# Layer-0 main loop trip layout for all engines, and the TensorE averaging step of the in-loop group-norm statistics

A Trainium2 kernel in raw Bass, reviewed for correctness before it was run.

## The reference

~~~python
import numpy as np
import jax
import jax.numpy as jnp
def _softmax(x, axis=-1):
    return jax.nn.softmax(x, axis=axis)
def _gelu(x):
    return jax.nn.gelu(x, approximate=True)
def _silu(x):
    return jax.nn.silu(x)
def _sigmoid(x):
    return jax.nn.sigmoid(x)
def _layernorm(x, axis=-1, eps=1e-5):
    m = jnp.mean(x, axis=axis, keepdims=True)
    v = jnp.var(x, axis=axis, keepdims=True)
    return (x - m) / jnp.sqrt(v + eps)
def _scatter_add(tgt, idx, src, axis=0):
    return tgt.at[idx].add(src)
def _segment_sum(src, seg, n):
    return jax.ops.segment_sum(src, seg, n)
kernel_name = 'mk_conv_preact_d2_conv_nchw64_c01b0d'
def setup_inputs(seed: int = 0):
    np.random.seed(seed)
    _w = jnp.asarray
    def _rec_inputs():
        import jax
        import jax.numpy as jnp
        _gk = jax.random.key(seed)
        x = -0.0003929 + 0.9999 * jax.random.normal(jax.random.fold_in(_gk, 1), (4, 64, 256, 256), jnp.float32)
        return x
    x = _rec_inputs()
    def _L0_conv_setup():
        import jax, jax.numpy as jnp
        import numpy as np
        PATCH = 8
        def _to_patches(t):
            b, c, H, W = t.shape
            t = t.reshape(b, c, H // PATCH, PATCH, W // PATCH, PATCH)
            return t.transpose(0, 1, 2, 4, 3, 5)
        def _from_patches(t):
            b, c, h, w, p1, p2 = t.shape
            return t.transpose(0, 1, 2, 4, 3, 5).reshape(b, c, h * p1, w * p2)
        key = jax.random.key(seed)
        ks = jax.random.split(key, 8)
        dim = 64
        hid = dim * 6
        x = jax.random.normal(ks[0], (4, dim, 256, 256), dtype=jnp.float32)
        w_hidden = jax.random.normal(ks[1], (hid, dim), dtype=jnp.float32) * 0.05
        b_hidden = jax.random.normal(ks[2], (hid,), dtype=jnp.float32) * 0.02
        w_dw = jax.random.normal(ks[3], (hid, 3, 3), dtype=jnp.float32) * 0.1
        b_dw = jax.random.normal(ks[4], (hid,), dtype=jnp.float32) * 0.02
        w_proj = jax.random.normal(ks[5], (dim, dim * 2), dtype=jnp.float32) * 0.05
        b_proj = jax.random.normal(ks[6], (dim,), dtype=jnp.float32) * 0.02
        ln_w = jnp.ones((dim * 2,), dtype=jnp.float32)
        ln_b = jnp.zeros((dim * 2,), dtype=jnp.float32)
        return {'x': x, 'w_hidden': w_hidden, 'b_hidden': b_hidden, 'w_dw': w_dw, 'b_dw': b_dw, 'w_proj': w_proj, 'b_proj': b_proj, 'ln_w': ln_w, 'ln_b': ln_b}
    _L0_conv_all = _L0_conv_setup()
    _L0_conv_in = {k: v for k, v in _L0_conv_all.items() if k in ('w_hidden', 'b_hidden', 'w_dw', 'b_dw', 'w_proj', 'b_proj', 'ln_w', 'ln_b', )}
    del _L0_conv_all
    def _L1_conv_setup():
        import jax, jax.numpy as jnp
        import numpy as np
        BN_EPS = 1e-05
        def _involution(x, w_reduce, b_reduce, bn_gamma, bn_beta, w_span, b_span):
            B, C, H, W = x.shape
            xp = jnp.pad(x, ((0, 0), (0, 0), (1, 1), (1, 1)))
            patches = jnp.stack([xp[:, :, i:i + H, j:j + W] for i in range(3) for j in range(3)], axis=2)
            r = jnp.einsum('oc,bchw->bohw', w_reduce, x) + b_reduce[None, :, None, None]
            mu = r.mean(axis=(0, 2, 3), keepdims=True)
            var = r.var(axis=(0, 2, 3), keepdims=True)
            rn = (r - mu) * jax.lax.rsqrt(var + BN_EPS)
            rn = jax.nn.relu(rn * bn_gamma[None, :, None, None] + bn_beta[None, :, None, None])
            kern = jnp.einsum('kc,bchw->bkhw', w_span, rn) + b_span[None, :, None, None]
            return jnp.einsum('bkhw,bckhw->bchw', kern, patches)
        key = jax.random.key(seed)
        ks = jax.random.split(key, 4)
        B, C, H, W = (8, 64, 128, 128)
        return {'x': jax.random.normal(ks[0], (B, C, H, W), jnp.float32), 'w_reduce': jax.random.normal(ks[1], (C, C), jnp.float32) * 0.05, 'b_reduce': jnp.zeros((C,), jnp.float32), 'bn_gamma': jnp.ones((C,), jnp.float32), 'bn_beta': jnp.zeros((C,), jnp.float32), 'w_span': jax.random.normal(ks[2], (9, C), jnp.float32) * 0.05, 'b_span': jnp.zeros((9,), jnp.float32), 'w_conv2': jax.random.normal(ks[3], (C, C, 3, 3), jnp.float32) * 0.02, 'b_conv2': jnp.zeros((C,), jnp.float32)}
    _L1_conv_all = _L1_conv_setup()
    _L1_conv_in = {k: v for k, v in _L1_conv_all.items() if k in ('w_reduce', 'b_reduce', 'bn_gamma', 'bn_beta', 'w_span', 'b_span', 'w_conv2', 'b_conv2', )}
    del _L1_conv_all
    return {
        "x": x,
        "L0_conv_w_hidden": _L0_conv_in["w_hidden"],
        "L0_conv_b_hidden": _L0_conv_in["b_hidden"],
        "L0_conv_w_dw": _L0_conv_in["w_dw"],
        "L0_conv_b_dw": _L0_conv_in["b_dw"],
        "L0_conv_w_proj": _L0_conv_in["w_proj"],
        "L0_conv_b_proj": _L0_conv_in["b_proj"],
        "L0_conv_ln_w": _L0_conv_in["ln_w"],
        "L0_conv_ln_b": _L0_conv_in["ln_b"],
        "L1_conv_w_reduce": _L1_conv_in["w_reduce"],
        "L1_conv_b_reduce": _L1_conv_in["b_reduce"],
        "L1_conv_bn_gamma": _L1_conv_in["bn_gamma"],
        "L1_conv_bn_beta": _L1_conv_in["bn_beta"],
        "L1_conv_w_span": _L1_conv_in["w_span"],
        "L1_conv_b_span": _L1_conv_in["b_span"],
        "L1_conv_w_conv2": _L1_conv_in["w_conv2"],
        "L1_conv_b_conv2": _L1_conv_in["b_conv2"],
    }
def reference(x, L0_conv_w_hidden, L0_conv_b_hidden, L0_conv_w_dw, L0_conv_b_dw, L0_conv_w_proj, L0_conv_b_proj, L0_conv_ln_w, L0_conv_ln_b, L1_conv_w_reduce, L1_conv_b_reduce, L1_conv_bn_gamma, L1_conv_bn_beta, L1_conv_w_span, L1_conv_b_span, L1_conv_w_conv2, L1_conv_b_conv2):
    import jax
    import jax.numpy as jnp
    def _L0_conv_ref(x, w_hidden, b_hidden, w_dw, b_dw, w_proj, b_proj, ln_w, ln_b):
        import jax, jax.numpy as jnp
        import numpy as np
        PATCH = 8
        def _to_patches(t):
            b, c, H, W = t.shape
            t = t.reshape(b, c, H // PATCH, PATCH, W // PATCH, PATCH)
            return t.transpose(0, 1, 2, 4, 3, 5)
        def _from_patches(t):
            b, c, h, w, p1, p2 = t.shape
            return t.transpose(0, 1, 2, 4, 3, 5).reshape(b, c, h * p1, w * p2)
        hidden = jnp.einsum('bchw,oc->bohw', x, w_hidden) + b_hidden[None, :, None, None]
        hid = hidden.shape[1]
        hidden = jax.lax.conv_general_dilated(hidden, w_dw[:, None, :, :], window_strides=(1, 1), padding='SAME', feature_group_count=hid, dimension_numbers=('NCHW', 'OIHW', 'NCHW')) + b_dw[None, :, None, None]
        q, k, v = jnp.split(hidden, 3, axis=1)
        q_fft = jnp.fft.rfft2(_to_patches(q))
        k_fft = jnp.fft.rfft2(_to_patches(k))
        out = jnp.fft.irfft2(q_fft * k_fft, s=(PATCH, PATCH))
        out = _from_patches(out).astype(x.dtype)
        mu = jnp.mean(out, axis=1, keepdims=True)
        var = jnp.var(out, axis=1, keepdims=True)
        out = (out - mu) / jnp.sqrt(var + 1e-05) * ln_w[None, :, None, None] + ln_b[None, :, None, None]
        output = v * out
        return jnp.einsum('bchw,oc->bohw', output, w_proj) + b_proj[None, :, None, None]
    def _L1_conv_ref(x, w_reduce, b_reduce, bn_gamma, bn_beta, w_span, b_span, w_conv2, b_conv2):
        import jax, jax.numpy as jnp
        import numpy as np
        BN_EPS = 1e-05
        def _involution(x, w_reduce, b_reduce, bn_gamma, bn_beta, w_span, b_span):
            B, C, H, W = x.shape
            xp = jnp.pad(x, ((0, 0), (0, 0), (1, 1), (1, 1)))
            patches = jnp.stack([xp[:, :, i:i + H, j:j + W] for i in range(3) for j in range(3)], axis=2)
            r = jnp.einsum('oc,bchw->bohw', w_reduce, x) + b_reduce[None, :, None, None]
            mu = r.mean(axis=(0, 2, 3), keepdims=True)
            var = r.var(axis=(0, 2, 3), keepdims=True)
            rn = (r - mu) * jax.lax.rsqrt(var + BN_EPS)
            rn = jax.nn.relu(rn * bn_gamma[None, :, None, None] + bn_beta[None, :, None, None])
            kern = jnp.einsum('kc,bchw->bkhw', w_span, rn) + b_span[None, :, None, None]
            return jnp.einsum('bkhw,bckhw->bchw', kern, patches)
        z = jax.nn.softplus(_involution(x, w_reduce, b_reduce, bn_gamma, bn_beta, w_span, b_span))
        y = jax.lax.conv_general_dilated(z, w_conv2, window_strides=(1, 1), padding=((1, 1), (1, 1)))
        y = y + b_conv2[None, :, None, None]
        return jax.nn.softplus(y)
    def _gn(v, G=32, eps=1e-5):
        B_, C_, H_, W_ = v.shape
        g = v.reshape(B_, G, C_ // G, H_, W_)
        m = jnp.mean(g, axis=(2, 3, 4), keepdims=True)
        s = jnp.var(g, axis=(2, 3, 4), keepdims=True)
        return ((g - m) / jnp.sqrt(s + eps)).reshape(v.shape)
    def _ln_c(v, eps=1e-6):
        m = jnp.mean(v, axis=1, keepdims=True)
        s = jnp.var(v, axis=1, keepdims=True)
        return (v - m) / jnp.sqrt(s + eps)
    def _ln_t(v, eps=1e-5):
        m = jnp.mean(v, axis=-1, keepdims=True)
        s = jnp.var(v, axis=-1, keepdims=True)
        return (v - m) / jnp.sqrt(s + eps)
    def _to_tokens(v):
        B_, C_, H_, W_ = v.shape
        return v.reshape(B_, C_, H_ * W_).transpose(0, 2, 1)
    def _from_tokens(t, like):
        B_, C_, H_, W_ = like.shape
        return t.transpose(0, 2, 1).reshape(B_, C_, H_, W_)
    x = x + _L0_conv_ref(_gn(x), L0_conv_w_hidden, L0_conv_b_hidden, L0_conv_w_dw, L0_conv_b_dw, L0_conv_w_proj, L0_conv_b_proj, L0_conv_ln_w, L0_conv_ln_b)
    x = x + _L1_conv_ref(_gn(x), L1_conv_w_reduce, L1_conv_b_reduce, L1_conv_bn_gamma, L1_conv_bn_beta, L1_conv_w_span, L1_conv_b_span, L1_conv_w_conv2, L1_conv_b_conv2)
    return x
_drawn_inputs = setup_inputs
def setup_inputs(seed=0):
    import zlib
    import numpy as np
    out = dict(_drawn_inputs(seed))
    spreads = {'L0_conv_ln_w': (1.0, 0.6),
     'L0_conv_ln_b': (0.0, 0.8),
     'L1_conv_b_reduce': (0.0, 0.8),
     'L1_conv_bn_gamma': (1.0, 0.6),
     'L1_conv_bn_beta': (0.0, 0.8),
     'L1_conv_b_span': (0.0, 0.479),
     'L1_conv_b_conv2': (0.0, 0.1)}
    factors = {'L0_conv_b_hidden': 8.0, 'L0_conv_b_proj': 3.08}
    for name, (base, spread) in spreads.items():
        noise = np.random.default_rng([zlib.crc32(name.encode()), seed]).standard_normal(out[name].shape)
        drawn = base * np.exp(spread * noise) if base else spread * noise
        out[name] = jnp.asarray(drawn.astype(out[name].dtype))
    for name, factor in factors.items():
        out[name] = (out[name] * factor).astype(out[name].dtype)
    return out
~~~

## The kernel before

This version passed the check below.

Parts that the change does not touch are left out, as marked.

~~~python
from contextlib import ExitStack
import numpy as np
import concourse.bass as bass
from concourse import mybir
ALU = mybir.AluOpType
ACT = mybir.ActivationFunctionType
AX_X = mybir.AxisListType.X
F32 = mybir.dt.float32
F16 = mybir.dt.float16
BF16 = mybir.dt.bfloat16
EXP_AND_LN = 6
RMAX = bass.bass_isa.ReduceOp.max
P = 128
C = 64
W = 256
WP = W + 2
PATCH = 8
R = 8
KQ = 4 * C
KV = KQ + P
XTRA = 9
GN_EPS = 1e-5
LN_EPS = 1e-5
BN_EPS = 1e-5
WSCALE = 256.0
GCOL = 64
ORDER = [0, 2, 1, 3]
TAPS = [(dr, dc) for dr in (-1, 0, 1) for dc in (-1, 0, 1)]
def strips_of_layer1(strips):
    return (strips + 1 + 3) // 4 * 4
def build_program(nc, A, NI, S):
    NS = NI * S
    ROWS = NS * R
    NG = NS * 4
    NB = NS // 2
    N1 = strips_of_layer1(NS)
    Y1R = R * (N1 + 2) + 10
    y1 = nc.dram_tensor("y1_scratch", (C, Y1R, W), F32, kind="Internal").ap()
    v_rows = nc.dram_tensor("v_rows_scratch", (11, P), F32, kind="Internal").ap()
    k_stack = nc.dram_tensor("k_stack_scratch", (2, 4, 32, 3, 256), BF16, kind="Internal").ap()
    y1_by_parity = y1.rearrange("c (r two) w -> c two r w", two=2)
    out_by_parity = A["out"].rearrange("c (r two) w -> c two r w", two=2)
    with ExitStack() as ctx:
        def sb(name, shape, dt=F32):
            return ctx.enter_context(nc.sbuf_tensor(name, shape, dt))
        def sem(name):
            return ctx.enter_context(nc.semaphore(name))
        bank_pair = [ctx.enter_context(nc.psum_tensor(f"banks{i}", [P, 2, 512], F32)) for i in range(4)]
        bank = [bank_pair[i // 2][:, i % 2, :] for i in range(8)]
        gn_scale = sb("gn_scale", [P, 2, NI])
        gn_bias = sb("gn_bias", [P, 2, NI])
        pair_avg = sb("pair_avg", [P, P])
        bn_alpha = sb("bn_alpha", [P, 1])
        bn_shift = sb("bn_shift", [P, 1])
# ... lines 55 to 77 left out
        with ExitStack() as ph:
            def tsb(name, shape, dt=F32):
                return ph.enter_context(nc.sbuf_tensor(name, shape, dt))
# ... lines 81 to 99 left out
            loaded = ph.enter_context(nc.semaphore("weights_loaded"))
            step = ph.enter_context(nc.semaphore("weight_step"))
            maxed = ph.enter_context(nc.semaphore("weight_max"))
            zeroed = ph.enter_context(nc.semaphore("zeros_made"))
            stored = ph.enter_context(nc.semaphore("zeros_stored"))
            turned = ph.enter_context(nc.semaphore("v_rows_turned"))
            v_loaded = ph.enter_context(nc.semaphore("v_rows_loaded"))
            transforms_loaded = ph.enter_context(nc.semaphore("transforms_loaded"))
            v_cleared = ph.enter_context(nc.semaphore("v_rows_cleared"))
            blk = ph.enter_context(nc.Block())
            loads = [(wh[:, 0:KQ], "wh"), (w_dw[:, :, 0:KQ], "w_dw"), (bh[:, 0:KQ], "b_hidden_rows"),
                     (bdw[:, 0:KQ], "w_dw_rows"), (bd[:, 0:KQ], "b_dw_rows"),
                     (b_sel[:], "b_sel"), (ln_wb[:], "ln_wb"), (proj_w[:], "w_projT"),
                     (wh[0:C, KQ:KV], "v_hiddenT"), (wh[C:P, KQ:KV], "v_hiddenT"),
                     (mean_w[:], "mean_w"), (b_proj[:], "b_proj"), (y_shift[:], "conv_b"), (tab0[:], "tab0"), (pair_avg[:], "pair_avg"),
                     (tap_w[:], "v_vecs")]
            @blk.sync
            def _(sp):
                with nc.allow_non_contiguous_dma(reason="eleven short rows, once"):
                    sp.dma_start(v_rows.rearrange("k p -> p k"), A["v_vecs"]).then_inc(turned, 16)
                for dst, name in loads:
                    sp.dma_start(dst, A[name]).then_inc(loaded, 16)
                with nc.allow_non_contiguous_dma(reason="short rows of the transforms, once"):
                    for part in range(2):
                        for half in range(2):
# ... lines 125 to 240 left out
        def group_norm_params(blk_sems, v, layer, mv, tmp, i0, i1, averages):
            step, asked, answered, count = blk_sems
            images = slice(i0, i1)
            def then(ins):
                count[0] += 1
# ... lines 246 to 265 left out
        IT = NB // NI
        LEAD = 2 if NI > 1 else 0
        with ExitStack() as ph:
            CH = 2 * R
            NC = (IT + LEAD) // 2
            NST = CH * W // 512
            xc = ph.enter_context(nc.sbuf_tensor("xc", [P, 2, CH * W], F32))
            mv = ph.enter_context(nc.sbuf_tensor("mv", [P, 1, 2], F32))
            tmp = ph.enter_context(nc.sbuf_tensor("tmp", [P, 3, 1], F32))
            loaded = [ph.enter_context(nc.semaphore(f"chunk_loaded{i}")) for i in range(2)]
            used = ph.enter_context(nc.semaphore("chunk_used"))
            step = ph.enter_context(nc.semaphore("gn0_step"))
            asked = ph.enter_context(nc.semaphore("gn0_asked"))
            answered = ph.enter_context(nc.semaphore("gn0_answered"))
# ... lines 280 to 290 left out
            def _(v):
# ... lines 292 to 297 left out
                v.wait_ge(used, NC)
                v.bn_aggr(mv[:, 0, :], x_stats[:, 0:IT, :].rearrange("p a k -> p (a k)")).then_inc(step, 1)
                v.wait_ge(step, 1)
                then = group_norm_params((step, asked, answered, [1]), v, 0, mv, tmp, 0, 1, bank[0])
# ... lines 302 to 307 left out
            def _(pe):
                pe.wait_ge(asked, 1)
                pe.matmul(bank[0][:, 0:2], pair_avg[:], tmp[:, 0:2, :].rearrange("p a i -> p (a i)"),
                          start=True, stop=True).then_inc(answered, 1)
        y_stats = sb("y_stats", [P, NS * 2, 6])
        with ExitStack() as ph:
            def tsb(name, shape, dt=F32):
                return ph.enter_context(nc.sbuf_tensor(name, shape, dt))
            def tsem(name):
                return ph.enter_context(nc.semaphore(name))
            SL = R + 3
            SLP = R + 4
# ... lines 320 to 352 left out
            par_ready = tsem("par_ready")
            xn_made = tsem("xn_made")
            xn_masked = tsem("xn_masked")
            hi_made = tsem("hi_made")
            below_copied = tsem("below_copied")
            low_made = tsem("low_made")
            stacks_ready = tsem("stacks_ready")
            qk_conv = tsem("qk_conv")
            qk_copied = tsem("qk_copied")
            v_conv = tsem("v_conv")
            v_copied = tsem("v_copied")
            v_hidden = tsem("v_hidden")
            v_begun = tsem("v_begun")
            v_tapped = tsem("v_tapped")
            k_freq = tsem("k_freq")
            k_swapped = tsem("k_swapped")
            q_copied = tsem("q_copied")
            q_im_ready = tsem("q_im_ready")
            k_read = tsem("k_read")
            u_made = tsem("u_made")
            u_step = tsem("u_step")
            u_summed = tsem("u_summed")
            means_ready = tsem("means_ready")
            u_ready = tsem("u_ready")
            inv_done = tsem("inv_done")
            sq_ready = tsem("sq_ready")
            w_ready = tsem("w_ready")
            var_done = tsem("var_done")
            log_ready = tsem("log0_ready")
            rs_ready = tsem("rs_ready")
            fin_done = tsem("fin_done")
            fin_read = tsem("fin_read")
            fin_step = tsem("fin_step")
            pair_ready = tsem("pair_ready")
            y_stored = [tsem(f"y_stored{b}") for b in range(2)]
            xs_loaded = tsem("xs_loaded")
            xs_read = tsem("xs_read")
            gn_step = tsem("gn0_next_step")
            gn_asked = tsem("gn0_next_asked")
            gn_answered = tsem("gn0_next_answered")
            blk = ph.enter_context(nc.Block())
            b_qk, b_f, b_v, b_y, b_o, b_var = (bank[0], bank[1]), (bank[2], bank[3]), bank[4], bank[5], bank[6], bank[7]
            freq = bank_pair[1][:].rearrange("p a (t c) -> p (a t) c", c=KQ)
            b_q, b_k = freq[:, :, 0:P], freq[:, :, P:KQ]
            by_block = lambda t: t.rearrange("p (g c) -> p g c", c=P)
            hidden_v = bank_pair[2][:].rearrange("p a n -> p (a n)")[:, 182:842].rearrange("p (c r) -> p c r", r=R + 2)
            by_column = lambda t: t.rearrange("p (c r) -> p c r", r=R)
            def run(eng, body, tail=None):
                body(0, True, NI > 1, None, False)
                start = 1
                for n in range(1, NI):
                    with eng.Fori(start, n * IT - 2) as i:
                        body(i, False, True, None, False)
                    with eng.Fori(n * IT - 2, n * IT - 1) as i:
                        body(i, False, n < NI - 1, n, False)
                    start = n * IT - 1
                with eng.Fori(start, NB - 1) as i:
                    body(i, False, False, None, False)
                with eng.Fori(NB - 1, NB) as i:
                    body(i, False, False, None, True)
                if tail:
                    tail()
            @blk.sync
            def _(sp):
                def load(row, b):
                    sp.dma_start(xr[b][0:C, 1:SL, :], A["x"][:, bass.ds(row, R + 2), :]).then_inc(x_loaded[b], 16)
                    sp.dma_start(xr[b][C:P, 0:SL - 1, :], A["x"][:, bass.ds(row, R + 2), :]).then_inc(x_loaded[b], 16)
                def load_res(row, b):
                    for h in range(2):
                        sp.dma_start(x_res[b][C * h:C * h + C],
                                     A["x"][:, bass.ds(row, R), 2 * GCOL * h:2 * GCOL * h + 2 * GCOL]).then_inc(res_loaded[b], 16)
                def store(row, b):
                    for h in range(2):
                        sp.dma_start(y1[:, bass.ds(row, R), 2 * GCOL * h:2 * GCOL * h + 2 * GCOL],
                                     ys[b][C * h:C * h + C]).then_inc(y_stored[b], 16)
                def load_stats(row):
                    for h in range(2):
                        sp.dma_start(xs[C * h:C * h + C].rearrange("p (r w) -> p r w", w=W),
                                     A["x"][:, bass.ds(row + R * h, R), :]).then_inc(xs_loaded, 16)
                def body(i, first, stats, image, last):
                    if stats:
                        row = (i + (IT + LEAD)) * (2 * R) + 1
                        if first:
                            load_stats(row)
                        else:
                            row, read = sp.snap(row), sp.snap(i + 0)
                            sp.wait_ge(xs_read, read)
                            load_stats(row)
                    for b in range(2):
                        if not (last and b == 1):
                            of, halves_before = i * 2 * R + (b + 2) * R, i * 4 + 2 * b + 2
                            if not first:
                                of, halves_before = sp.snap(of), sp.snap(halves_before)
                            sp.wait_ge(xn_made, halves_before)
                            load(of, b)
                        if not (first and b == 0):
                            to, of_res, pairs_before = i * 2 * R + b * R, i * 2 * R + (b + 1) * R + 1, i * 4 + 2 * b
                            if not first:
                                to, of_res, pairs_before = sp.snap(to), sp.snap(of_res), sp.snap(pairs_before)
                            sp.wait_ge(pair_ready, pairs_before)
                            load_res(of_res, 1 - b)
# ... lines 454 to 456 left out
                for b in range(2):
                    load(R * b, b)
                    load_res(R * b + 1, b)
                run(sp, body)
                sp.wait_ge(pair_ready, 2 * NS)
                store(NS * R, 1)
# ... lines 463 to 467 left out
            def _(pool):
# ... lines 469 to 488 left out
                def less_mean(i, k):
                    pool.wait_ge(means_ready, i * 8 + k)
                    u4 = u[:].rearrange("p (t c) -> p t c", t=4)
                    nc.gpsimd.tensor_tensor(u4, u4, u_mean[:].unsqueeze(2).to_broadcast([P, 4, P]), ALU.subtract)\
                        .then_inc(u_ready, 1)
                def body(i, first, stats, image, last):
                    for k in range(8):
                        if k % 4 == 2:
# ... lines 497 to 508 left out
                for half in range(2):
                    low_parts(0, half)
                run(pool, body, tail)
            @blk.tensor
            def _(pe):
# ... lines 514 to 527 left out
                def conv_v(b, cg, before_last):
                    n = 0
                    def one(src, dc, w):
                        nonlocal n
                        px = src[:, GCOL * cg + dc + 1:GCOL * cg + dc + 1 + GCOL, :].rearrange("p c r -> p (c r)")
                        r = pe.matmul(b_v[:], w, px, start=n == 0, stop=n == 13)
                        n += 1
                        return r
# ... lines 536 to 542 left out
                def hidden(b, cg):
                    for h in range(2):
                        cols = slice(GCOL * cg + 33 * h, GCOL * cg + 33 * h + 33)
                        out = hidden_v[:, 33 * h:33 * h + 33]
                        pe.matmul(out[:, :, 0:R], hid_hi[:], hi_lo[b][0][:, cols, :], start=True, stop=False)
                        pe.matmul(out[:, :, R:R + 2], hid_hi[:], hi_lo[b][2][:, cols, R - 2:R], start=False, stop=False)
                        pe.matmul(out[:, :, 2:R + 2], hid_lo[:], hi_ind[b][:, cols, :], start=False, stop=False)
                        pe.matmul(out[:, :, 0:2], hid_lo_top[:], hi_pair[b][:, cols, 0:2], start=False, stop=False)
                        last = pe.matmul(out[:, :, 0:2], hid_bias_top[:], hi_ind[b][:, cols, 0:2], start=False, stop=True)
                    last.then_inc(v_hidden, 1)
                def project(i, k):
                    pe.wait_ge(log_ready, i * 4 + (k - 2) // 2)
                    pe.wait_ge(w_ready, i * 8 + (k - 2))
                    if not (k and isinstance(i, int) and i == NB):
                        pe.wait_ge(v_tapped, i * 32 + 8 * (k // 2))
                    for h in range(2):
                        pe.matmul(b_var[C * h:C * h + C, :], proj_shift[:], v_s[(k + h) % 4][:], start=True, stop=True)
                    for h in range(2):
                        last = pe.matmul(b_y[C * h:C * h + C, :], proj_scale[:], w_v[(k + h) % 4][:], start=True, stop=True)
                    last.then_inc(fin_done, 1)
                def inverse(i, k, any_before):
                    pe.wait_ge(u_ready, i * 8 + k)
                    if any_before:
                        pe.wait_ge(w_ready, i * 8 + (k - 1))
                    by_patch = b_o[:].rearrange("c (half t p x) -> c p t half x", half=2, t=2, p=2)
                    for p in range(2):
                        for t in range(2):
                            block = slice(P * (2 * p + t), P * (2 * p + t) + P)
                            last = pe.matmul(by_patch[:, p, t], u[:, block], idft[:], start=True, stop=True)
                    last.then_inc(inv_done, 1)
                def forward():
                    for part in range(2):
                        for half in range(2):
                            for p in range(2):
                                px, fr = slice(C * p, C * p + C), slice(C * part + 32 * half, C * part + 32 * half + 32)
                                last = pe.matmul(b_f[p][fr, :], dft[px, part, :], qk[px, 2 * half:2 * half + 2, :],
                                                 start=True, stop=True)
                    last.then_inc(k_freq, 1)
                def transform_ready(i, k, any_before):
                    pe.wait_ge(qk_copied, i * 16 + (2 * k + 2))
                    if any_before:
                        pe.wait_ge(k_read, i * 8 + k)
                        pe.wait_ge(q_copied, i * 8 + k)
                def variance(i, k, any_before):
                    pe.wait_ge(sq_ready, i * 8 + (k - 1))
                    if any_before:
                        pe.wait_ge(fin_read, i * 4 + (k - 3) // 2)
                    for h in range(2):
                        last = pe.matmul(b_var[C * h:C * h + C, :], mean_w[:, 0:C], sq[(k + h + 1) % 2][:], start=True, stop=True)
                    last.then_inc(var_done, 1)
                def averages(image):
                    pe.wait_ge(gn_asked, 2 * image - 1)
                    for q in range(4):
                        for a in range(2):
                            made = pe.matmul(b_v[32 * q:32 * q + 32, a:a + 1], pair_avg[:, 32 * q:32 * q + 32], tmp[:, a, :],
                                             start=True, stop=True)
                    made.then_inc(gn_answered, 1)
                    pe.wait_ge(gn_asked, 2 * image)
                def body(i, first, stats, image, last):
                    for k in range(8):
                        b = k // 4
                        cg = ORDER[k % 4]
                        if k % 4 == 0:
                            pe.wait_ge(stacks_ready, i * 2 + (b + 1))
                            pe.wait_ge(hi_made, i * 2 + (b + 1))
                        for t in range(4):
                            if t % 2 == 0 and not (first and k == 0):
                                pe.wait_ge(qk_copied, i * 16 + (2 * k - 1 + t // 2))
                            made = conv(b, b_qk[t // 2][:, KQ * (t % 2):KQ * (t % 2) + KQ], 4 * cg + t)
                            if t % 2:
                                made.then_inc(qk_conv, 1)
                            if t == 0 and k % 2 == 0 and not (first and k == 0):
                                transform_ready(i, k - 1, True)
                                forward()
                            if t == 0 and not (first and k < 2):
                                inverse(i, k - 1, not (first and k == 2))
                            if t == 1 and k % 2:
                                pe.wait_ge(v_copied, i * 4 + (k + 1) // 2)
                                if not (first and k < 5):
                                    pe.wait_ge(fin_read, i * 4 + (k - 3) // 2)
                                hidden(b, cg)
                            if t == 2 and k % 2 == 0 and not (first and k < 4):
                                project(i, k)
                            if t == 3 and k % 2 and not (first and k < 3):
                                variance(i, k, not (first and k < 5))
                        if k % 2 == 0:
                            if not (first and k == 0):
                                pe.wait_ge(v_tapped, i * 32 + 8 * (k // 2))
                            if image is not None and k == 4:
                                averages(image)
                            conv_v(b, cg, lambda: transform_ready(i, k, not (first and k == 0))).then_inc(v_conv, 1)
                            forward()
                def tail():
                    transform_ready(NB, -1, True)
                    forward()
                    inverse(NB, -1, True)
                    project(NB, 0)
                    inverse(NB, 0, True)
                    variance(NB, 1, True)
                    project(NB, 2)
                run(pe, body, tail)
            @blk.scalar
            def _(act):
                def normed(s, b, half):
                    if half == 0:
                        act.wait_ge(x_loaded[b], (s - b) * 16 + 32)
                        act.wait_ge(par_ready, s + 1)
                        if not isinstance(s, int) or s >= 1:
                            act.wait_ge(low_made, s * 2)
                            act.wait_ge(hi_made, s + 0)
                    cols = slice(W // 2 * half, W // 2 * half + W // 2)
                    act.activation(xn[:, cols, 0:SL], xr[b][:, :, cols].rearrange("p s w -> p w s"), ACT.Identity,
                                   bias=par[b][:, 1:2], scale=par[b][:, 0:1]).then_inc(xn_made, 1)
# ... lines 656 to 664 left out
                def v_copy(i, k, ring_used):
                    act.wait_ge(v_conv, i * 4 + (k // 2 + 1))
                    if ring_used:
                        act.wait_ge(fin_done, i * 4 + (k - 4) // 2 + 1)
                    act.activation(v_s[k % 4][:], b_v[:], ACT.Copy, scale=inv_wscale[:, 0:1]).then_inc(v_copied, 1)
                def middle_tap(i, k, ring_used):
                    act.wait_ge(v_hidden, i * 4 + (k + 1) // 2)
# ... lines 672 to 695 left out
                def next_root(image):
# ... lines 697 to 699 left out
                    act.activation(g_root[:, 1:2], g_root[:, 0:1], ACT.Exp, scale=-0.5).then_inc(gn_answered, 1)
                def body(i, first, stats, image, last):
                    for k in range(8):
                        if image is not None and k == 6:
# ... lines 704 to 733 left out
                normed(1, 1, 0)
                run(act, body, tail)
            @blk.vector
            def _(v):
# ... lines 738 to 822 left out
                def x_chunk(i):
                    v.wait_ge(xs_loaded, i * 32 + 32)
                    for n in range(4):
                        last = v.bn_stats(x_stats[:, bass.ds(i + (IT + LEAD), 1), 6 * n:6 * n + 6].rearrange("p a k -> p (a k)"),
                                          xs[:, 512 * n:512 * n + 512])
                    last.then_inc(xs_read, 1)
# ... lines 829 to 832 left out
                def next_means(image):
                    mean, var = mv[:, :, 0], mv[:, :, 1]
                    v.wait_ge(xs_read, (image + 1) * IT - (IT + LEAD))
                    then(v.bn_aggr(mv[:, 0, :], x_stats[:, image * IT:image * IT + IT, :].rearrange("p a k -> p (a k)")))
                    then(v.tensor_tensor(tmp[:, 0, :], mean, mean, ALU.mult))
                    then(v.tensor_tensor(tmp[:, 1, :], tmp[:, 0, :], var, ALU.add))
                    v.tensor_copy(tmp[:, 0, :], mean).then_inc(gn_asked, 1)
                def next_variance(image):
                    v.wait_ge(gn_answered, 3 * image - 2)
                    v.tensor_copy(tmp[:, 0:2, :], b_v[:, 0:2].rearrange("p (a i) -> p a i", i=1)).then_inc(gn_step, 1)
                    gn_steps[0] += 1
                    v.wait_ge(gn_step, gn_steps[0])
# ... lines 845 to 847 left out
                def next_params(image):
# ... lines 849 to 855 left out
                    for col, src in ((0, gn_scale), (1, gn_bias)):
                        then(v.tensor_copy(tab0[:, S * image:S * image + S, col:col + 1],
                                           src[:, 0:1, image:image + 1].to_broadcast([P, S, 1])))
                def body(i, first, stats, image, last):
                    for k in range(8):
                        if image is not None and k == 2:
# ... lines 862 to 904 left out
                both_stacks(0, 0)
                run(v, body, tail)
        tab1 = sb("tab1", [P, N1 + 2, 10])
        wr = sb("wr", [P, P])
        with ExitStack() as ph:
            def tsb(name, shape, dt=F32):
                return ph.enter_context(nc.sbuf_tensor(name, shape, dt))
            def tsem(name):
                return ph.enter_context(nc.semaphore(name))
# ... lines 914 to 932 left out
            NQ = NS // 4
            @blk.sync
            def _(sp):
# ... lines 936 to 938 left out
                def load(i, b, first):
                    rows = [(i * 4 + b) * R + (R + 4 * h) for h in range(2)]
                    if not first:
                        rows = [sp.snap(row) for row in rows]
                        sp.wait_ge(r_made, i * 8 + 2 * (b - 3))
                    for h, row in enumerate(rows):
                        sp.dma_start(yc[b][C * h:C * h + C], y1[:, bass.ds(row, 4), :]).then_inc(y_loaded[b], 16)
                for b in range(4):
                    load(0, b, True)
                if NQ > 1:
                    with sp.Fori(1, NQ) as i:
                        for b in range(4):
                            load(i, b, False)
            @blk.scalar
            def _(act):
# ... lines 954 to 957 left out
            def _(pe):
                pe.wait_ge(asked, 1)
                pe.matmul(bank[0][:, 0:2 * NI], pair_avg[:], tmp[:, 0:2, :].rearrange("p a i -> p (a i)"),
                          start=True, stop=True).then_inc(answered, 1)
                pe.wait_ge(scaled, 1)
# ... lines 963 to 973 left out
                for img in range(NI):
# ... lines 975 to 978 left out
                    if NQ // NI > j0:
                        with pe.Fori(j0, NQ // NI) as j:
                            for b in range(4):
                                products(img, j, b, False)
                pe.wait_ge(asked, 3)
                pe.matmul(bank[1][:, 0:2], half_avg[:], acc[:, 0:2], start=True, stop=True).then_inc(answered, 1)
            @blk.vector
            def _(v):
                PERI = 2 * NS // NI
# ... lines 988 to 1000 left out
                last.then_inc(scaled, 1)
                with v.Fori(0, NQ) as i:
                    for b in range(4):
                        for h in range(2):
# ... lines 1005 to 1039 left out
        with ExitStack() as ph:
            def tsb(name, shape, dt=F32):
                return ph.enter_context(nc.sbuf_tensor(name, shape, dt))
            def tsem(name):
                return ph.enter_context(nc.semaphore(name))
# ... lines 1045 to 1108 left out
            NB1 = N1 // 4
            def run1(eng, body):
                body(0, True)
                if NB1 > 1:
                    with eng.Fori(1, NB1) as i:
                        body(i, False)
            @blk.sync
            def _(sp):
# ... lines 1117 to 1122 left out
                def store(r, b):
                    for h in range(2):
                        sp.dma_start(out_by_parity[:, h, bass.ds(r, 4), :], by_row(res[b][C * h:C * h + C]))\
                            .then_inc(out_stored[b], 16)
                def stack_parts(made, b):
                    sp.wait_ge(third_made, made)
                    sp.dma_start(k_stack[b % 2].rearrange("q j p f -> (q j) p f"), k_parts[:]).then_inc(parts_stored, 16)
                def stack_back(h, b):
                    for p in range(3):
                        sp.dma_start(by_half(kern_parts[b][C * h + 18 * p:C * h + 18 * p + 18]),
                                     k_stack[b % 2, 2 * h:2 * h + 2, 0:18, p, :].rearrange("w j f -> j w f")).then_inc(parts_stacked[b % 2], 16)
                def body(i, first):
                    for k in range(4):
                        to, of, of_a, of_a1 = (i * 16 + n for n in (4 * (k - 3), 4 * (k + 2), 4 * (k + 2), 4 * (k + 2) + 1))
                        normed_before, made, given = i * 4 + (k + 1), i * 4 + (k + 2), i * 4 + (k - 1)
                        given_out, stored = i * 4 + (k - 2), i * 64 + 16 * (k + 2)
                        if not first:
                            to, of, of_a, of_a1 = (sp.snap(n) for n in (to, of, of_a, of_a1))
                            normed_before, made, given = (sp.snap(n) for n in (normed_before, made, given))
                            given_out, stored = sp.snap(given_out), sp.snap(stored)
                        sp.wait_ge(mid_normed, normed_before)
                        load_a(of_a, of_a1, k % 2)
                        stack_parts(made, k + 1)
                        if not (first and k < 3):
                            sp.wait_ge(out_ready, given_out)
# ... lines 1148 to 1167 left out
                for h in range(2):
                    stack_back(h, 0)
                run1(sp, body)
                for b in range(2):
                    sp.wait_ge(out_stored[b], 32 * ((N1 - 2 - b) // 2))
# ... lines 1173 to 1179 left out
            def _(pool):
# ... lines 1181 to 1185 left out
                last.then_inc(zeroed, 1)
                def body(i, first):
                    for k in range(4):
                        if not (first and k < 3):
# ... lines 1190 to 1194 left out
                        for n in range(6):
# ... lines 1196 to 1200 left out
                            nc.gpsimd.tensor_tensor(part_sum[:], prod[0][:] if n == 0 else part_sum[:], prod[n + 1][:], ALU.add)\
                                .then_inc(pool_step, 1)
                run1(pool, body)
            @blk.tensor
            def _(pe):
                def select(n, b, j):
                    for h in range(2):
                        px = slice(C * h, C * h + C)
                        last = pe.matmul(b_kern[j % 2][:, h, :], sel[px, n, :], kern_parts[b][px, :], start=True, stop=True)
                    last.then_inc(kern_done, 1)
# ... lines 1211 to 1217 left out
                def conv(b, h, products):
# ... lines 1219 to 1222 left out
                    if n == 5:
                        last.then_inc(conv_done[h], 1)
                def body(i, first):
                    for k in range(4):
                        b = k % 2
# ... lines 1228 to 1278 left out
                select(1, 0, 1)
                run1(pe, body)
            @blk.scalar
            def _(act):
# ... lines 1283 to 1344 left out
                def conv_log(v, b):
                    act.wait_ge(exp2_step, v * 3 + 3)
                    act.activation(ab2[b][:], ab2[b][:], ACT.Ln, bias=1.0).then_inc(log2_ready, 1)
                def body(i, first):
                    for k in range(4):
                        any_1, any_2 = not (first and k < 1), not (first and k < 2)
# ... lines 1351 to 1366 left out
                        if any_2:
                            conv_abs(v, bv, 1, False)
                            conv_exp(v, bv)
                        bn_relu(u2, 0)
# ... lines 1371 to 1380 left out
                params(1, 1)
                norm_mid(0, 0, False)
                norm_mid(1, 1, False)
                norm_up(0, 0)
                norm_down(0, 0)
                for u in range(2):
# ... lines 1387 to 1389 left out
                    if u == 0:
                        second_parts(u)
                run1(act, body)
            @blk.vector
            def _(v):
# ... lines 1395 to 1414 left out
                def residual(i, k, age, h):
                    b, rb = (k - age) % 2, (k - age) % 4
                    strip = i * 4 + (k - age)
                    part = slice(512 * h, 512 * h + 512)
                    if h:
                        v.wait_ge(exp2_step, i * 12 + (3 * (k - age) + 2))
# ... lines 1421 to 1425 left out
                    v.scalar_tensor_tensor(res[b][:, part], b_c[h][:], neg_b[:, 0:1], flat(xb[rb])[:, part],
                                           ALU.max, ALU.add).then_inc(resid_added[h], 1)
                def body(i, first):
                    for k in range(4):
                        b = k % 2
# ... lines 1431 to 1466 left out
                third_parts(0)
                run1(v, body)
def shape_constants(NI, S):
    NS, N1 = NI * S, strips_of_layer1(NI * S)
# ... lines 1471 to 1489 left out
    ch = m % C
    out["pair_avg"] = (ch[:, None] // 2 == ch[None, :] // 2) / 4.0
    out["half_avg"] = (ch[:, None] == ch[None, :]) / 2.0
    tab0 = np.ones((P, NS + 2, 6))
# ... lines 1494 to 1529 left out
def kernel(**inputs):
    import concourse.bacc as _bacc
    from concourse.bass_utils import run_bass_kernel_spmd as _run
    g = {n: np.asarray(a) for n, a in inputs.items()}
    x = g["x"]
    NI, _, H, _ = x.shape
    S = H // R
# ... lines 1537 to 1546 left out
    arrays["w_dw"] = np.broadcast_to(taps[None], (P, 9, KQ))
    rows = np.zeros((P, KQ), x.dtype)
    b_rows, d_rows = rows.copy(), rows.copy()
    for part in range(2):
        p0 = C + 9 * part
        rows[p0:p0 + 9] = taps
        b_rows[p0:p0 + 9] = g["L0_conv_b_hidden"][:KQ]
        d_rows[p0 + 4] = g["L0_conv_b_dw"][:KQ]
    arrays["w_dw_rows"], arrays["b_hidden_rows"], arrays["b_dw_rows"] = rows, b_rows, d_rows
    arrays["ln_wb"] = np.stack([g["L0_conv_ln_w"], g["L0_conv_ln_b"]], axis=1)
    arrays["w_projT"] = g["L0_conv_w_proj"].T
# ... lines 1558 to 1561 left out
    for part in (0, 64, 96):
        for p in range(2):
            rows = slice(part + 9 * p, part + 9 * p + 9)
            span[C * p:C * p + C, rows] = g["L1_conv_w_span"].T
            span_b[rows, 0] = g["L1_conv_b_span"]
            for n in range(9):
                sel[part + 9 * p + n, n, C * p:C * p + C] = 1
# ... lines 1569 to 1580 left out
    arrays = {n: np.ascontiguousarray(a) for n, a in arrays.items()}
    nc = _bacc.Bacc("TRN2", target_bir_lowering=False, num_devices=1)
    A, feeds = {}, {}
    for name, a in arrays.items():
        feeds[f"in_{name}_dram"] = a
        A[name] = nc.dram_tensor(f"in_{name}_dram", a.shape, mybir.dt.from_np(a.dtype), kind="ExternalInput").ap()
    A["out"] = nc.dram_tensor("out_0_dram", (C, R * N1, W), F32, kind="ExternalOutput").ap()
# ... lines 1588 to 1592 left out
~~~

## The change

The shared loop driver `run` gives trip 1 a one-trip loop of its own when an image has more than four trips, so the long steady loop starts at trip 2. The averaging matmuls that combine group-norm statistics for the next image are split over the contraction. Each 32-row output column is now built from two 64-partition products accumulated in PSUM, in the same 64-row by 32-column shape that the forward transforms use.

~~~diff
--- before.py
+++ after.py
@@ -399,8 +399,12 @@
             by_column = lambda t: t.rearrange("p (c r) -> p c r", r=R)
             def run(eng, body, tail=None):
                 body(0, True, NI > 1, None, False)
                 start = 1
+                if IT > 4:
+                    with eng.Fori(1, 2) as i:
+                        body(i, False, NI > 1, None, False)
+                    start = 2
                 for n in range(1, NI):
                     with eng.Fori(start, n * IT - 2) as i:
                         body(i, False, True, None, False)
                     with eng.Fori(n * IT - 2, n * IT - 1) as i:
@@ -593,10 +597,12 @@
                 def averages(image):
                     pe.wait_ge(gn_asked, 2 * image - 1)
                     for q in range(4):
                         for a in range(2):
-                            made = pe.matmul(b_v[32 * q:32 * q + 32, a:a + 1], pair_avg[:, 32 * q:32 * q + 32], tmp[:, a, :],
-                                             start=True, stop=True)
+                            for h in range(2):
+                                rows = slice(C * h, C * h + C)
+                                made = pe.matmul(b_v[32 * q:32 * q + 32, a:a + 1], pair_avg[rows, 32 * q:32 * q + 32],
+                                                 tmp[rows, a, :], start=h == 0, stop=h == 1)
                     made.then_inc(gn_answered, 1)
                     pe.wait_ge(gn_asked, 2 * image)
                 def body(i, first, stats, image, last):
                     for k in range(8):
~~~

## The check

The check is the build for the chip, then a run in the instruction-level simulator with its race detector on. The run must end, and the outputs must be finite and agree with the reference within bounds. The ways it can end:

A. it passes
B. a data race: two accesses to the same memory (SBUF, PSUM or DRAM) that nothing orders, a PSUM bank conflict among them
C. a semaphore race: a wait that different increments can meet, or an increment or clear that is not ordered with a wait and can change what the wait sees
D. deadlock or hang: instructions wait on each other for ever, whether the build finds the cycle, the simulator stops, or the run times out
E. NaN or inf turns up in an output or on the way
F. wrong values: finite, but they differ from the reference by more than the check allows
G. a read of memory that was never written or still holds another tile's data, or an access out of bounds
H. the build refuses the kernel: no space, an operand or instruction that the hardware rules do not allow, or a check of the builder such as low-precision accumulation
I. the chip stops the program with an error

## The review, before the run

**Loop split.** For the reference shape S = 32, NS = 128, NB = 64 and IT = 16.
- The loops were body(0), [1,14), [14,15), [15,30), [30,31), [31,46), [46,47), [47,63), [63,64). Only the first now becomes [1,2) and [2,14).
- Every trip still runs once and in order. `IT > 4` keeps [2, IT-2) non-empty.
- One-trip `Fori` loops already exist in the passing version, so the form is not new.
- The new body gets `(i, False, NI > 1, None, False)`. With NI > 1 this equals what [1,14) passed; with NI = 1 it equals what the final steady loop passed.

**Semaphore thresholds.** The visible waits are functions of `i` (`i * 16 + ...`, `i * 32 + 8 * (k // 2)`), so an extra copy of the body changes no target. The counter `gn_steps[0] += 1` advances only in image bodies, and each of those is still emitted once. Engines loop separately and meet only through cumulative semaphores.

**Statistics chunks.** Trips 0..45 carry stats, which is 46 chunks filling x_stats 18..63. `v.wait_ge(xs_read, (image + 1) * IT - (IT + LEAD))` asks for 14, 30 and 46. All three are reached before trips 14, 30 and 46, and trip 1 still counts.

**Averages, arithmetic.** `pair_avg` holds 0.25 where channel pairs match modulo 64, so each output sums four partitions, two per half. The products over rows 0:64 and 64:128 add up to the old K=128 product. Only fp32 summation order may change.

**Averages, written-bits.**
- `start=h == 0` clears the bits of bank 4 in quadrant q and writes column a. The h = 1 matmul follows at once, finds the bit set and adds.
- The start for a = 1 clears column 0's bit but not its data. Column 0's group is already closed, and the old code did the same.
- `hidden_v` also occupies part of bank 4. The `v_tapped` wait at k = 4 precedes `averages`, and the last `hidden` group was stopped at k = 3.

**Averages, ordering.**
- `gn_asked` ≥ 2·image−1 orders the writes of `tmp` before PE reads them.
- There are now 16 matmuls instead of 8, but only the last `made` increments `gn_answered`. The count is still one, and matmuls complete in program order.
- DVE waits `gn_answered` ≥ 3·image−2 before it reads `b_v` and overwrites `tmp`.
- PE waits `gn_asked` ≥ 2·image before `conv_v` reuses the bank.

**Operands.** Stationary and moving slices share start partition 0 or 64. The output starts at 0, 32, 64 or 96. `forward` already issues 64-row, 32-column tiles at these positions. `pair_avg` and the columns of `tmp` that are read are fully written, so no NaN enters.

**Least trusted place.** The h = 0 and h = 1 matmuls sit in different row tiles (rows 0–63 and 64–127) and write the same bank and quadrant back to back with no wait. The Trainium skill's PSUM page says that different row tiles may not access one bank at the same time. It reports silently wrong sums on silicon at one or two columns, and these matmuls have one column.

`forward` and `select` send their two row halves to different banks; this code does not. It is a real hardware hazard. A checker that models concurrent row tiles would report a PSUM conflict.

The check here is the simulator. Both writes come from one engine in program order, and accumulation across consecutive PE instructions is the normal ordered case. A detector that orders accesses by engine and semaphore sees nothing unordered, and the simulated sum is right. A pass would not clear this code for the chip; one K=128 matmul, or separate banks added afterwards, would be safer.

Chances: A 67%, B 20%, C 1%, D 2%, E 1%, F 3%, G 1%, H 4%, I 1%.

Forecast: A.

## The result

The version failed with a data race.

~~~text
PsumBankConflict: PSUM bank conflict (core 0): PE WRITE(banks2) and the earlier PE WRITE(banks2) both use PSUM bank 4, partitions 0-31, and nothing orders them: the earlier instruction is PE instruction #9676 and engine PE is only synchronized with PE instructions through #9603. PSUM collision: two Tensor Engine matmuls from different row tiles (stationary operands at SBUF partitions 0 and 64, tiling mode 64x32) write the same PSUM bank quadrant (partitions 0-31 and 0-31) without ordering. The PE array runs different row tiles of one tiling mode concurrently; on trn2 this is NRT error 1004 (PSUM_COLLISION) at 4 or more fp32 columns per matmul and silently wrong sums at 1-2 columns. Order the two with a semaphore wait, or put them on different banks. (neuron-cc's scheduler fences such pairs, in a pass concourse does not run; Tile serializes the accesses to each PSUM bank.)
Prior Instruction I-4845 :  PE Matmult wait:S[gn0_next_asked]>=1 out=[dt.float32@banks2_set:[[1024, 32], [1, 1]]] in=[dt.float32@tmp0_set:[[3, 64], [1, 1]], dt.float32@pair_avg_set:[[128, 64], [1, 32]]] start_tensor_calc=True stop_tensor_calc=False tile_size=(64, 32) tile_position=(0, 0) 
Current Instruction I-4846 :  PE Matmult out=[dt.float32@banks2_set:[[1024, 32], [1, 1]]] in=[dt.float32@tmp0_set+192:[[3, 64], [1, 1]], dt.float32@pair_avg_set+8192:[[128, 64], [1, 32]]] start_tensor_calc=False stop_tensor_calc=True tile_size=(64, 32) tile_position=(64, 0) 
~~~

## The repair

A later version passed the same check. Against the failing version:

~~~diff
--- before.py
+++ after.py
@@ -301,20 +301,23 @@
                 then = group_norm_params((step, asked, answered, [1]), v, 0, mv, tmp, 0, 1, bank[0])
                 for col, src in ((0, gn_scale), (1, gn_bias)):
                     then(v.tensor_copy(tab0[:, 0:S, col:col + 1], src[:, 0:1, 0:1].to_broadcast([P, S, 1])))
             @blk.scalar
             def _(act):
                 group_norm_root(act, asked, answered, tmp)
             @blk.tensor
             def _(pe):
                 pe.wait_ge(asked, 1)
-                pe.matmul(bank[0][:, 0:2], pair_avg[:], tmp[:, 0:2, :].rearrange("p a i -> p (a i)"),
-                          start=True, stop=True).then_inc(answered, 1)
+                for q in range(4):
+                    for a in range(2):
+                        made = pe.matmul(bank[0][32 * q:32 * q + 32, a:a + 1], pair_avg[:, 32 * q:32 * q + 32], tmp[:, a, :],
+                                         start=True, stop=True)
+                made.then_inc(answered, 1)
         y_stats = sb("y_stats", [P, NS * 2, 6])
         with ExitStack() as ph:
             def tsb(name, shape, dt=F32):
                 return ph.enter_context(nc.sbuf_tensor(name, shape, dt))
             def tsem(name):
                 return ph.enter_context(nc.semaphore(name))
             SL = R + 3
             SLP = R + 4
             xr = [tsb(f"xr{b}", [P, SL, W]) for b in range(2)]
@@ -394,30 +397,28 @@
             b_qk, b_f, b_v, b_y, b_o, b_var = (bank[0], bank[1]), (bank[2], bank[3]), bank[4], bank[5], bank[6], bank[7]
             freq = bank_pair[1][:].rearrange("p a (t c) -> p (a t) c", c=KQ)
             b_q, b_k = freq[:, :, 0:P], freq[:, :, P:KQ]
             by_block = lambda t: t.rearrange("p (g c) -> p g c", c=P)
             hidden_v = bank_pair[2][:].rearrange("p a n -> p (a n)")[:, 182:842].rearrange("p (c r) -> p c r", r=R + 2)
             by_column = lambda t: t.rearrange("p (c r) -> p c r", r=R)
             def run(eng, body, tail=None):
                 body(0, True, NI > 1, None, False)
                 start = 1
-                if IT > 4:
-                    with eng.Fori(1, 2) as i:
-                        body(i, False, NI > 1, None, False)
-                    start = 2
-                for n in range(1, NI):
-                    with eng.Fori(start, n * IT - 2) as i:
-                        body(i, False, True, None, False)
-                    with eng.Fori(n * IT - 2, n * IT - 1) as i:
-                        body(i, False, n < NI - 1, n, False)
+                for n in range(1, NI + 1):
+                    end = n * IT - 2 if n < NI else NB - 1
+                    for i0, i1 in ((start, start + 1), (start + 1, end)):
+                        if i0 < i1:
+                            with eng.Fori(i0, i1) as i:
+                                body(i, False, n < NI, None, False)
+                    if n < NI:
+                        with eng.Fori(end, end + 1) as i:
+                            body(i, False, n < NI - 1, n, False)
                     start = n * IT - 1
-                with eng.Fori(start, NB - 1) as i:
-                    body(i, False, False, None, False)
                 with eng.Fori(NB - 1, NB) as i:
                     body(i, False, False, None, True)
                 if tail:
                     tail()
             @blk.sync
             def _(sp):
                 def load(row, b):
                     sp.dma_start(xr[b][0:C, 1:SL, :], A["x"][:, bass.ds(row, R + 2), :]).then_inc(x_loaded[b], 16)
                     sp.dma_start(xr[b][C:P, 0:SL - 1, :], A["x"][:, bass.ds(row, R + 2), :]).then_inc(x_loaded[b], 16)
@@ -590,24 +591,20 @@
                 def variance(i, k, any_before):
                     pe.wait_ge(sq_ready, i * 8 + (k - 1))
                     if any_before:
                         pe.wait_ge(fin_read, i * 4 + (k - 3) // 2)
                     for h in range(2):
                         last = pe.matmul(b_var[C * h:C * h + C, :], mean_w[:, 0:C], sq[(k + h + 1) % 2][:], start=True, stop=True)
                     last.then_inc(var_done, 1)
                 def averages(image):
                     pe.wait_ge(gn_asked, 2 * image - 1)
-                    for q in range(4):
-                        for a in range(2):
-                            for h in range(2):
-                                rows = slice(C * h, C * h + C)
-                                made = pe.matmul(b_v[32 * q:32 * q + 32, a:a + 1], pair_avg[rows, 32 * q:32 * q + 32],
-                                                 tmp[rows, a, :], start=h == 0, stop=h == 1)
+                    for a in range(2):
+                        made = pe.matmul(b_v[:, a:a + 1], pair_avg[:], tmp[:, a, :], start=True, stop=True)
                     made.then_inc(gn_answered, 1)
                     pe.wait_ge(gn_asked, 2 * image)
                 def body(i, first, stats, image, last):
                     for k in range(8):
                         b = k // 4
                         cg = ORDER[k % 4]
                         if k % 4 == 0:
                             pe.wait_ge(stacks_ready, i * 2 + (b + 1))
                             pe.wait_ge(hi_made, i * 2 + (b + 1))
~~~

## Which parts matter

Each of these was run through the same check:

- only the part of the repair at lines 310 to 311 (from `pe.matmul(bank[0][:, 0:2], pair_avg[:], tmp[:, 0:2, :].rearrange("p a `) of the failing version: failed with a data race, as before
- only the part of the repair at lines 403 to 414 (from `if IT > 4:`) of the failing version: failed with a data race, as before
- only the part of the repair at lines 599 to 604 (from `for q in range(4):`) of the failing version: passed the check

## Why

**The fault.** The change splits one 128-row product into two 64-row products that write the same output:

`for h in range(2):`
`rows = slice(C * h, C * h + C)`
`made = pe.matmul(b_v[32 * q:32 * q + 32, a:a + 1], pair_avg[rows, 32 * q:32 * q + 32],`
`tmp[rows, a, :], start=h == 0, stop=h == 1)`

With C = 64, h = 0 takes its operands from partitions 0–63 and h = 1 from partitions 64–127. The output slice does not depend on `h`. So two row tiles of the PE array write the same column of the same 32 partitions of `b_v`, which is `bank[4]`.

**How the message comes about.**
- The prior instruction I-4845 reads `tmp0_set` and `pair_avg_set` at offset 0 and has tile position (0, 0). That is q = 0, a = 0, h = 0.
- It waits for `gn0_next_asked` ≥ 1. `2 * image - 1` is 1 for image 1, so this is the first call of `averages`.
- The current instruction I-4846 reads `tmp0_set+192`, which is 64 partitions of 3 elements. It reads `pair_avg_set+8192`, which is 64 rows of 128. Its tile position is (64, 0), so it is the h = 1 half of the same sum.
- Both write bank 4, partitions 0–31, in tiling mode 64x32.
- The wait `pe.wait_ge(gn_asked, 2 * image - 1)` stands before both products, and `pe.wait_ge(gn_asked, 2 * image)` stands after all of them. Nothing stands between them. The message says PE is synchronized with its own instructions only through #9603, and the earlier write is #9676.

Program order on one engine does not order these two writes, because different row tiles of one tiling mode run concurrently. The flags `start=h == 0, stop=h == 1` mark an accumulation group. They do not make the second product wait for the first.

The version before had the same loops over `q` and `a`, but each product took all 128 rows. Successive columns then came from the same row tile, and different `q` wrote different quadrants.

**What repairs it.** The part at lines 599 to 604 alone passed. It writes

`pe.matmul(b_v[:, a:a + 1], pair_avg[:], tmp[:, a, :], start=True, stop=True)`

The contraction of 128 fits the array, so the two halves are summed inside one matmul. No second row tile takes part in the sum. This is a cure, not a way of silencing the check.

Dropping the loop over `q` is not what matters: the version before kept that loop with full rows and passed. That old form together with the new trip split was not run.

**What has nothing to do with it.** The part at lines 403 to 414, which rewrites the loops from `if IT > 4:`, failed alone with the race as before. The part at lines 310 to 311, which reshapes the first image's averaging on `bank[0]`, also failed alone. Since lines 599 to 604 passed alone, the trip split of the failing version is compatible with the check.

**Not settled.** The report names only the first pair. The same pattern repeats for every `q` and `a`, and also between the h = 1 product of column 0 and the h = 0 product of column 1. A semaphore wait between the halves and different banks are the remedies the message suggests (different banks would also need a later add); neither was run.

## On a chip

It would be expected to do harm. The Trainium skill's page "PSUM — Partial Sum Buffer" reports that two TensorE writes from different row tiles of one tiling mode into one bank and quadrant give silently wrong sums at one or two fp32 columns, and these products have one column. The group-norm scale and bias of the later images would then be wrong with no error raised; this rests on that page and the tool message, not on a run on a chip.

## The review in hindsight

The review named the cause and chose another letter. It said that the two halves "write the same bank and quadrant back to back with no wait" and called this "a real hardware hazard". It even foresaw that "A checker that models concurrent row tiles would report a PSUM conflict."

The step that went wrong is "Both writes come from one engine in program order, and accumulation across consecutive PE instructions is the normal ordered case." It assumed that the race detector takes program order on PE as an order between any two matmuls. Nothing in the printed code showed that for different row tiles. The accumulation printed in `hidden` passes each stationary operand whole and does not slice it by partition.

The kernel itself pointed the other way. `forward` splits rows by `px` and sends each half to its own bank through `b_f[p]`, as the review noted. The hardware rule it cited gives no exemption to accumulation or to a single engine. The list of outcomes also counts a PSUM bank conflict as a race, and the check runs with a race detector.

The review's findings on the loop split and the semaphore counts agree with the run of lines 599 to 604 alone, which passed. No passing run tested its arithmetic of the two-part sum.

## What to carry to other kernels

When a change slices the contraction of a matmul by partitions, compare the row start of every pair of products that write the same PSUM bank and quadrant. If the rows start at different tile positions in one tiling mode, do not count on program order or accumulation flags to order the writes: look for one full-row matmul, separate banks, or, between the two, an explicit drain or a wait on a semaphore that the earlier matmul or a later one increments, and check each such pair, those of successive sums included. When a review finds a stated hardware hazard in the code, assume that a detector of such hazards will report it unless something shown says otherwise.
